# A change to a kernel

A Trainium2 kernel in Tile for eight cores. Each change is traced through the code before it is run; then its result is given, and at the end why.

## The inputs

From the reference program:

~~~python
kernel_name = 'mk_macaron_d1_jaxref_r8_64c3c9'
_drawn_inputs = setup_float32
def setup_float32(seed: int=0):
    np.random.seed(seed)
    _w = jnp.asarray
    def _L0_attn_setup():
        import jax, jax.numpy as jnp
        import numpy as np
        import math
        DIM = 128
        HEADS = 16
        DIM_K = DIM // HEADS
        SEQ = 256
        def _rope_tables(seq_len, dim):
            pos = jnp.arange(seq_len, dtype=jnp.float32)[:, None]
            freqs = jnp.exp(jnp.arange(0, dim, 2, dtype=jnp.float32) * (-math.log(10000.0) / dim))
            ang = pos * freqs
            return (jnp.cos(ang), jnp.sin(ang))
        def _apply_rope(x, cos, sin):
            even = x[..., ::2]
            odd = x[..., 1::2]
            return jnp.concatenate([even * cos - odd * sin, even * sin + odd * cos], axis=-1)
        key = jax.random.key(0)
        ks = jax.random.split(key, 6)
        B, S, D = (2, SEQ, DIM)
        scale = 1.0 / math.sqrt(D)
        return {'x': jax.random.normal(ks[0], (B, S, D), dtype=jnp.float32), 'wq': jax.random.normal(ks[1], (D, D), dtype=jnp.float32) * scale, 'wk': jax.random.normal(ks[2], (D, D), dtype=jnp.float32) * scale, 'wv': jax.random.normal(ks[3], (D, D), dtype=jnp.float32) * scale, 'wo_w': jax.random.normal(ks[4], (D, D), dtype=jnp.float32) * scale, 'wo_b': jax.random.normal(ks[5], (D,), dtype=jnp.float32) * 0.01}
    _L0_attn_in = _L0_attn_setup()
    def _L0_ffn_setup():
        import jax, jax.numpy as jnp
        import numpy as np
        E = 16
        K = 4
        B, S, H, I = (4, 128, 128, 256)
        key = jax.random.key(0)
        k0, k1, k2, k3 = jax.random.split(key, 4)
        scale = 0.02
        return {'hidden_states': jax.random.normal(k0, (B, S, H), jnp.float32), 'router_w': jax.random.normal(k1, (H, E), jnp.float32) * scale, 'router_b': jnp.zeros((E,), jnp.float32), 'w1': jax.random.normal(k2, (E, H, I), jnp.float32) * scale, 'b1': jnp.zeros((E, I), jnp.float32), 'w2': jax.random.normal(k3, (E, I, H), jnp.float32) * scale, 'b2': jnp.zeros((E, H), jnp.float32)}
    _L0_ffn_in = _L0_ffn_setup()
    _d = {'L0_attn_x': _L0_attn_in['x'], 'L0_attn_wq': _L0_attn_in['wq'], 'L0_attn_wk': _L0_attn_in['wk'], 'L0_attn_wv': _L0_attn_in['wv'], 'L0_attn_wo_w': _L0_attn_in['wo_w'], 'L0_attn_wo_b': _L0_attn_in['wo_b'], 'L0_ffn_router_w': _L0_ffn_in['router_w'], 'L0_ffn_router_b': _L0_ffn_in['router_b'], 'L0_ffn_w1': _L0_ffn_in['w1'], 'L0_ffn_b1': _L0_ffn_in['b1'], 'L0_ffn_w2': _L0_ffn_in['w2'], 'L0_ffn_b2': _L0_ffn_in['b2']}
    _x0 = _d['L0_attn_x']
    _d['L0_attn_x'] = jax.random.normal(jax.random.fold_in(jax.random.key(0), 1), (1, 2048, 128), dtype=_x0.dtype)
    del _x0
    return _d
def setup_float32(seed=0):
    import zlib
    import numpy as np
    out = dict(_drawn_inputs(seed))
    spreads = {'L0_ffn_router_b': (0.0, 0.1), 'L0_ffn_b1': (0.0, 0.8), 'L0_ffn_b2': (0.0, 0.1)}
    factors = {'L0_attn_wo_b': 4.698, 'L0_ffn_w1': 2.998, 'L0_ffn_w2': 2.694}
    for name, (base, spread) in spreads.items():
        noise = np.random.default_rng([zlib.crc32(name.encode()), seed]).standard_normal(out[name].shape)
        drawn = base * np.exp(spread * noise) if base else spread * noise
        out[name] = jnp.asarray(drawn.astype(out[name].dtype))
    for name, factor in factors.items():
        out[name] = (out[name] * factor).astype(out[name].dtype)
    return out
def setup_inputs():
    return {k: jnp.asarray(v).astype(jnp.bfloat16) for k, v in setup_float32(0).items()}
~~~

## The kernel

This version passes the check below.

~~~python
import math
import numpy as np
import concourse.bass as bass
from concourse import mybir
BF = mybir.dt.bfloat16
F32 = mybir.dt.float32
U32 = mybir.dt.uint32
ALU = mybir.AluOpType
ACTF = mybir.ActivationFunctionType
AX = mybir.AxisListType
E, I, H = 16, 256, 128
NH, DK = 16, 8
KC = 128 + NH * 9
LIMIT = 70.0
GROUPS = [list(range(8))]
def input_shard_spec():
    return {"L0_attn_x": (None, ("core_a", "core_b", "hbm"), None)}
def _rope_table():
    pos = np.arange(2048, dtype=np.float32)[:, None]
    freqs = np.exp(np.arange(0, 128, 2, dtype=np.float32) * (-math.log(10000.0) / 128)).astype(np.float32)
    ang = (pos * freqs).astype(np.float32)
    cos, sin = np.cos(ang), np.sin(ang)
    out = np.zeros((8, 128, 2, 256), np.float32)
    for r in range(8):
        for t in range(2):
            rows = r * 256 + 2 * np.arange(128) + t
            for half in range(2):
                out[r, half * 64:(half + 1) * 64, 0, t * 128:(t + 1) * 128] = cos[rows].T
                out[r, half * 64:(half + 1) * 64, 1, t * 128:(t + 1) * 128] = sin[rows].T
    return out.reshape(8, 128, 512)
def _consts():
    ident = np.eye(128, dtype=np.float32)
    mask = np.zeros((128, 4), np.float32)
    mask[np.arange(128), (np.arange(128) // 8) % 4] = 1.0
    iota = np.tile(np.arange(16, dtype=np.uint32), (128, 4)).view(np.float32)
    return np.concatenate([ident, mask, iota], axis=1)
def kernel(tc, ins, outs):
    nc = tc.nc
    ET = mybir.EngineType
    x_in = ins["L0_attn_x"]
    rope_dram = nc.inline_tensor(_rope_table(), name="rope_tab")
    const_dram = nc.inline_tensor(_consts(), name="const_tab")
    from contextlib import ExitStack
    with ExitStack() as ctx:
        P = ctx.enter_context(tc.sbuf_pool(name="persist", bufs=1))
        W = ctx.enter_context(tc.sbuf_pool(name="work", bufs=2))
        HB = ctx.enter_context(tc.sbuf_pool(name="hid", bufs=6))
        JB = ctx.enter_context(tc.sbuf_pool(name="hidj", bufs=10))
        SM = ctx.enter_context(tc.sbuf_pool(name="small", bufs=4))
        PB = ctx.enter_context(tc.sbuf_pool(name="probs", bufs=4))
        PSP = ctx.enter_context(tc.psum_pool(name="ps", bufs=1))
        count = [0]
        def bank(b, shape, nm, dt=F32):
            count[0] += 1
            return PSP.tile(shape, dt, name=f"{nm}_{count[0]}", offset=2048 * b)
        x_bf = P.tile([128, 2, H], BF, name="x_bf")
        cst = P.tile([128, 196], F32, name="cst")
        ident = cst[:, 0:128]
        maskj = cst[:, 128:132]
        iota4 = cst[:, 132:196].bitcast(U32).rearrange("p (j e) -> p j e", j=4)
        b1p = P.tile([128, I], BF, name="b1p")
        b1T = P.tile([128, 2, E], F32, name="b1T")
        ind = [P.tile([128, 4, 128], BF, name=f"ind{u}") for u in range(4)]
        warm = P.tile([128, 512], BF, name="warm")
        econ = P.tile([128, 3], F32, name="econ")
        nhalf = P.tile([128, 1], F32, name="nhalf")
        w1 = [P.tile([128, 4, I], BF, name=f"w1_{j}") for j in range(4)]
        w2 = [P.tile([128, 4, I], BF, name=f"w2_{j}") for j in range(4)]
        rw = P.tile([128, E], BF, name="rw")
        rwf = P.tile([128, E], F32, name="rwf")
        identb = P.tile([128, 128], BF, name="identb")
        maskT = P.tile([128, 4, 128], BF, name="maskT")
        rb = P.tile([128, E], BF, name="rb")
        b2r = P.tile([16, H], BF, name="b2r")
        wraw = P.tile([128, 4, 128], BF, name="wraw")
        wob = P.tile([128, H], BF, name="wob")
        rope = P.tile([128, 2, 256], F32, name="rope")
        nc.vector.memset(warm[:], 0.0)
        nc.vector.memset(b1p[:], 0.0)
        nc.gpsimd.memset(nhalf[:], -0.5)
        nc.gpsimd.memset(econ[:], math.e)
        def load_w1(j, eng):
            eng.dma_start(out=w1[j][:], in_=ins["L0_ffn_w1"][4 * j:4 * j + 4, :, :].rearrange("e h i -> h e i"))
        def load_w2(j, eng):
            eng.dma_start(out=w2[j][:], in_=ins["L0_ffn_w2"][4 * j:4 * j + 4, :, :].rearrange("e (p c) h -> p e (c h)", c=2))
        def row(ap, n):
            return ap.rearrange("(o e) -> o e", o=1).broadcast_to([128, n])
        pid = nc.partition_id()
        nc.sync.dma_start(out=x_bf[:], in_=x_in[0, :, :].rearrange("(p t) h -> p t h", t=2))
        nc.scalar.dma_start(out=b1p[0:16, :], in_=ins["L0_ffn_b1"][:, :])
        nc.sync.dma_start(out=cst[:], in_=const_dram[:, :])
        for i, n in enumerate(("wq", "wk", "wv", "wo_w")):
            nc.gpsimd.dma_start(out=wraw[:, i, :], in_=ins["L0_attn_" + n][:, :])
        load_w1(0, nc.sync)
        nc.sync.dma_start(out=rw[:], in_=ins["L0_ffn_router_w"][:, :])
        nc.sync.dma_start(out=rb[:], in_=row(ins["L0_ffn_router_b"][:], E))
        nc.scalar.preload_act_table(ACTF.Gelu)
        load_w1(1, nc.sync)
        load_w1(2, nc.sync)
        load_w2(0, nc.sync)
        nc.sync.dma_start(out=b2r[:], in_=ins["L0_ffn_b2"][:, :])
        load_w1(3, nc.sync)
        load_w2(1, nc.sync)
        load_w2(2, nc.sync)
        load_w2(3, nc.sync)
        nc.vector.tensor_copy(out=identb[:], in_=ident)
        nc.sync.dma_start(out=rope[:].rearrange("p a b -> p (a b)"), in_=rope_dram[bass.ds(pid, 1), :, :].rearrange("o p f -> (o p) f"))
        nc.sync.dma_start(out=wob[:], in_=row(ins["L0_attn_wo_b"][:], H))
        def ind_copy(u):
            nc.scalar.copy(out=ind[u][:], in_=ident[:, 4 * u:4 * u + 4].unsqueeze(2).broadcast_to([128, 4, 128]))
        pool_pid = nc.gpsimd.partition_id()
        pool_slot = [(pool_pid + (i + 1)) % 8 for i in range(7)]
        def warm_up(n, b):
            wps = bank(b, [128, 512], "wps")
            for _ in range(n):
                nc.tensor.matmul(wps[:], lhsT=warm[:, 0:128], rhs=warm[:], start=True, stop=True)
        warm_up(6, 7)
        def ln_stats(src):
            st = SM.tile([128, 6], F32, tag="st", name="st")
            nc.vector.bn_stats(out=st[:], in_=src)
            mv = SM.tile([128, 2], F32, tag="mv", name="mv")
            nc.vector.bn_aggr(out=mv[:], in_=st[:])
            rs = SM.tile([128, 1], F32, tag="rs", name="rs")
            ve = SM.tile([128, 1], F32, tag="ve", name="ve")
            nc.vector.tensor_scalar_add(ve[:], mv[:, 1:2], 1e-5)
            nc.gpsimd.tensor_tensor(out=rs[:], in0=ve[:], in1=nhalf[:], op=ALU.pow)
            return mv, rs
        def ln_apply(src, dst, mv, rs):
            nc.vector.tensor_scalar(out=dst, in0=src, scalar1=mv[:, 0:1], scalar2=rs[:], op0=ALU.subtract, op1=ALU.mult)
        class Moe:
            def __init__(self, t, xs, nm, xT, ps, hps, pos, engs, share=()):
                self.share = share
                self.t, self.xs, self.nm = t, xs, f"{nm}{t}"
                self.ps, self.hps, self.pos = ps, hps, pos
                self.xTf_copy, self.c_copy = engs
                self.hT, self.hp, self.po, self.added, self.pooled = {}, {}, {}, 0, False
                self.xT = xT[:, t * 128:(t + 1) * 128]
                self.acc = [P.tile([128, H], F32, name=f"acc{self.nm}_{k}") for k in range(3)]
            def pre(self):
                mv, rs = ln_stats(self.xs)
                yield
                xn = W.tile([128, H], F32, tag="xn", name="xn")
                ln_apply(self.xs, xn[:], mv, rs)
                ch = bank(self.ps, [128, 512], "ch")
                pt, pl, pc, pb = ch[:, 0:128], ch[:, 128:144], ch[0:16, 144:272], ch[:, 272:400]
                nc.tensor.transpose(out=pt, in_=xn[:], identity=ident)
                nc.vector.tensor_copy(out=self.xT, in_=pt)
                xTf = W.tile([128, H], F32, tag="xTf", name="xTf")
                self.xTf_copy(out=xTf[:], in_=pt)
                yield
                nc.tensor.matmul(pl, lhsT=xTf[:], rhs=rwf[:], start=True, stop=True)
                lg = SM.tile([128, E], F32, tag="lg", name="lg")
                nc.vector.tensor_tensor(out=lg[:], in0=pl, in1=rb[:], op=ALU.add)
                v8 = SM.tile([128, 8], F32, tag="v8", name="v8")
                nc.vector.max(out=v8[:], in_=lg[:])
                z = SM.tile([128, 3], F32, tag="z", name="z")
                nc.vector.tensor_tensor(out=z[:], in0=v8[:, 1:4], in1=v8[:, 0:1].broadcast_to([128, 3]), op=ALU.subtract)
                ez = P.tile([128, 4], F32, name=f"ez{self.nm}")
                nc.gpsimd.memset(ez[:, 0:1], 1.0)
                nc.gpsimd.tensor_tensor(out=ez[:, 1:4], in0=econ[:], in1=z[:], op=ALU.pow)
                i8 = SM.tile([128, 8], U32, tag="i8", name="i8")
                nc.vector.max_index(out=i8[:], in_max=v8[:], in_values=lg[:])
                eq = SM.tile([128, 4, E], F32, tag="eq", name="eq")
                nc.vector.tensor_tensor(out=eq[:], in0=iota4, in1=i8[:, 0:4].unsqueeze(2).broadcast_to([128, 4, E]), op=ALU.is_equal)
                ssum = SM.tile([128, 1], F32, tag="ssum", name="ssum")
                nc.vector.tensor_reduce(out=ssum[:], in_=ez[:], axis=AX.X, op=ALU.add)
                eqw = SM.tile([128, 4, E], F32, tag="eqw", name="eqw")
                nc.vector.tensor_tensor(out=eqw[:], in0=eq[:], in1=ez[:].unsqueeze(2).broadcast_to([128, 4, E]), op=ALU.mult)
                ri = SM.tile([128, 1], F32, tag="ri", name="ri")
                nc.vector.reciprocal(out=ri[:], in_=ssum[:])
                em = SM.tile([128, E], F32, tag="em", name="em")
                nc.vector.tensor_reduce(out=em[:], in_=eqw[:].rearrange("p j e -> p e j"), axis=AX.X, op=ALU.add)
                self.cw = P.tile([128, E], F32, name=f"cw{self.nm}")
                nc.vector.tensor_scalar(out=self.cw[:], in0=em[:], scalar1=ri[:], scalar2=0.5, op0=ALU.mult, op1=ALU.mult)
                yield
                nc.tensor.transpose(out=pc, in_=self.cw[:], identity=ident)
                cT = SM.tile([16, 128], BF, tag="cT", name="cT")
                self.c_copy(out=cT[:], in_=pc)
                yield
                nc.tensor.matmul(pb, lhsT=cT[:], rhs=b2r[:], start=True, stop=True)
                pbS = W.tile([128, H], F32, tag="pbS", name="pbS")
                self.c_copy(out=pbS[:], in_=pb)
                self.pool_add(pbS)
                yield
            def bias(self, u):
                hp = bank(self.hps[u], [128, 2, 4, 128], "hp")
                for c in range(2):
                    nc.tensor.matmul(hp[:, c, :, :], lhsT=b1p[:].rearrange("e (p c) -> e c p", c=2)[:, c, :],
                                     rhs=ind[u][:], start=True, stop=True, skip_group_check=True)
                self.hp[u] = hp
            def l1(self, u):
                if u not in self.hp:
                    self.bias(u)
                hp = self.hp.pop(u)
                for c in range(2):
                    for ee in range(4):
                        wt = w1[u][:, ee, :].rearrange("h (p c) -> h c p", c=2)
                        nc.tensor.matmul(hp[:, c, ee, :], lhsT=wt[:, c, :], rhs=self.xT, start=False, stop=True,
                                         skip_group_check=True)
                hT = HB.tile([128, 2, 4, 128], BF, tag="hT", name="hT")
                nc.scalar.activation(out=hT[:].rearrange("p c e n -> p (c e n)"), in_=hp[:].rearrange("p c e n -> p (c e n)"), func=ACTF.Gelu)
                self.hT[u] = [[hT[:, c, ee, :] for c in range(2)] for ee in range(4)]
            def l2(self, u):
                hT = self.hT.pop(u)
                po = self.po[u] = bank(self.pos[u], [128, 4, H], "po")
                for ee in range(4):
                    for c in range(2):
                        nc.tensor.matmul(po[:, ee, :], lhsT=hT[ee][c], rhs=w2[u][:, ee, c * 128:(c + 1) * 128],
                                         start=(c == 0), stop=(c == 1))
            def pool_add(self, what):
                acc = self.acc[2][:]
                nc.gpsimd.tensor_tensor(out=acc, in0=acc if self.pooled else self.xs, in1=what[:], op=ALU.add)
                self.pooled = True
            def add(self, u):
                po = self.po.pop(u)
                self.added += 1
                for ee in range(4):
                    e = 4 * u + ee
                    cw = self.cw[:, e:e + 1]
                    if ee == 3 and u in self.share:
                        tmp = W.tile([128, H], F32, tag="tmp", name="tmp")
                        nc.scalar.activation(out=tmp[:], in_=po[:, ee, :], func=ACTF.Copy, scale=cw)
                        self.pool_add(tmp)
                        continue
                    acc = self.acc[ee % 2]
                    if self.added == 1 and ee < 2:
                        nc.vector.tensor_scalar(out=acc[:], in0=po[:, ee, :], scalar1=cw, scalar2=None, op0=ALU.mult)
                    else:
                        nc.vector.scalar_tensor_tensor(out=acc[:], in0=po[:, ee, :], scalar=cw, in1=acc[:],
                                                       op0=ALU.mult, op1=ALU.add)
                    if ee == 1 and self.added == 4:
                        nc.vector.tensor_tensor(out=acc[:], in0=acc[:], in1=self.acc[2][:], op=ALU.add)
            def final(self, dst):
                nc.vector.tensor_tensor(out=dst, in0=self.acc[0][:], in1=self.acc[1][:], op=ALU.add)
        def joint(ms, xT, e, b):
            u, ee = e // 4, e % 4
            hp = bank(b, [128, 2, 256], "hj")
            hT = JB.tile([128, 2, 256], BF, tag="hj", name="hj")
            for c in range(2):
                nc.tensor.matmul(hp[:, c, :], lhsT=w1[u][:, ee, :].rearrange("h (p c) -> h c p", c=2)[:, c, :], rhs=xT[:], start=True, stop=True)
            for c in range(2):
                nc.scalar.activation(out=hT[:, c, :], in_=hp[:, c, :], func=ACTF.Gelu, bias=b1T[:, c, e:e + 1])
            for m in ms:
                m.hT.setdefault(u, []).append([hT[:, c, m.t * 128:(m.t + 1) * 128] for c in range(2)])
        def step(g, n=1):
            for _ in range(n):
                next(g, None)
        wT = P.tile([128, 6, 128], BF, name="wT")
        def prep_bias():
            pw = bank(5, [128, 2, 128], "pw", BF)
            for c in range(2):
                nc.tensor.transpose(out=pw[:, c, :], in_=b1p[:].rearrange("e (p c) -> e c p", c=2)[:, c, :], identity=identb[:])
            nc.scalar.copy(out=b1T[:], in_=pw[:, :, 0:E])
        def prep_weights(b):
            pw = bank(b, [128, 4, 128], "pw", BF)
            for i in range(4):
                nc.tensor.transpose(out=pw[:, i, :], in_=wraw[:, i, :], identity=identb[:])
            yield
            for i in range(2):
                pt = pw[:, i, :].rearrange("p (e two) -> p two e", two=2)
                nc.scalar.copy(out=wT[:, 2 * i, :].rearrange("p (two e) -> p two e", two=2), in_=pt)
                nc.scalar.mul(wT[:, 2 * i + 1, 0:64], pt[:, 1, :], -1.0)
                nc.scalar.copy(out=wT[:, 2 * i + 1, 64:128], in_=pt[:, 0, :])
            nc.scalar.copy(out=wT[:, 4:6, :], in_=pw[:, 2:4, :])
            yield
        x1 = [P.tile([128, H], F32, name=f"x1_{t}") for t in range(2)]
        kv_own = [P.tile([128, KC + 2 * t], BF, name=f"kv_own{t}") for t in range(2)]
        kv_rem = [P.tile([128, 8, KC + 2 * t], BF, name=f"kv_rem{t}") for t in range(2)]
        qmax = P.tile([128, 2], F32, name="qmax")
        kv_ord = [[P.tile([128, KC], BF, name=f"kv_ord{t}_{i}") for i in range(7)] for t in range(2)]
        qm = [P.tile([128, 4, 128], BF, name=f"qm{t}") for t in range(2)]
        for t in range(2):
            nc.gpsimd.memset(kv_own[t][:, 128:KC], 1.0)
        def heads(ap, d):
            return ap.rearrange("p (h d) -> p h d", h=NH)
        def qkv(t, cc, qb):
            mv, rs = ln_stats(x1[t][:])
            xn = W.tile([128, H], BF, tag="xnb", name="xnb")
            ln_apply(x1[t][:], xn[:], mv, rs)
            pt = bank(qb[0], [128, 128], "qkvt", BF)[:]
            nc.tensor.transpose(out=pt, in_=xn[:], identity=identb[:])
            xT2 = W.tile([128, H], BF, tag="xT2", name="xT2")
            nc.vector.tensor_copy(out=xT2[:], in_=pt)
            yield
            pk = bank(qb[0], [128, 2, 128], "kps")
            for ab in range(2):
                nc.tensor.matmul(pk[:, ab, :], lhsT=wT[:, 2 + ab, :], rhs=xT2[:], start=True, stop=True)
            t1 = W.tile([128, 2, 128], F32, tag="t1", name="t1")
            nc.vector.tensor_tensor(out=t1[:], in0=pk[:], in1=rope[:, :, t * 128:(t + 1) * 128], op=ALU.mult)
            nc.vector.tensor_tensor(out=kv_own[t][:, 0:128], in0=t1[:, 0, :], in1=t1[:, 1, :], op=ALU.add)
            pv_ = bank(qb[2], [128, 128], "vps")
            nc.tensor.matmul(pv_[:], lhsT=xT2[:], rhs=wT[:, 4, :], start=True, stop=True)
            nc.scalar.copy(out=heads(kv_own[t][:, 128:KC], 9)[:, :, 0:8], in_=heads(pv_[:], 8))
            def q_mm():
                pq = bank(qb[1], [128, 2, 128], "qps")
                for ab in range(2):
                    nc.tensor.matmul(pq[:, ab, :], lhsT=wT[:, ab, :], rhs=xT2[:], start=True, stop=True)
                return pq
            nc.vector.tensor_reduce(out=kv_own[1][:, KC + t:KC + t + 1], in_=kv_own[t][:, 0:128], axis=AX.X, op=ALU.max, apply_absolute_value=True)
            if qb[1] != qb[0]:
                pq = q_mm()
            recv = cc.sems[t]
            inc = cc.remote_dma_broadcast_einops(kv_rem[t][:], kv_own[t][:], remote_sem=recv, repeat="R p f -> S p R f")
            cc.wait_inc(recv, inc, acquire=[kv_rem[t][:]])
            if qb[1] == qb[0]:
                yield
                pq = q_mm()
            t2 = W.tile([128, 2, 128], F32, tag="t2", name="t2")
            nc.vector.tensor_tensor(out=t2[:], in0=pq[:], in1=rope[:, :, t * 128:(t + 1) * 128], op=ALU.mult)
            qT = W.tile([128, 128], BF, tag="qT", name="qT")
            nc.vector.tensor_tensor(out=qT[:], in0=t2[:, 0, :], in1=t2[:, 1, :], op=ALU.add)
            nc.vector.tensor_tensor(out=qm[t][:], in0=qT[:].unsqueeze(1).broadcast_to([128, 4, 128]), in1=maskT[:], op=ALU.mult)
            nc.vector.tensor_reduce(out=qmax[:, t:t + 1], in_=qT[:], axis=AX.X, op=ALU.max, apply_absolute_value=True)
            yield
        def reorder(t):
            for i in range(7):
                nc.gpsimd.tensor_copy(out=kv_ord[t][i][:], in_=kv_rem[t][:, bass.ds(pool_slot[i], 1), 0:KC].rearrange("p o f -> p (o f)"))
        scale = 1.0 / math.sqrt(DK)
        att = [P.tile([128, H], BF, name=f"att{t}") for t in range(2)]
        x2 = [P.tile([128, H], F32, name=f"x2_{t}") for t in range(2)]
        xw = [P.tile([128, H], F32, name=f"xw_{t}") for t in range(2)]
        class Attn:
            lag = []
            turn = 0
            def __init__(self, qt):
                self.qt = qt
                self.pv = bank(4 + qt, [128, NH, 9], "pv")
                self.n = 0
                self.prs = []
            def half(self, src):
                half, kT, vv = self.n % 2, src[:, 0:128], heads(src[:, 128:KC], 9)
                first, last = self.n == 0, self.n == 31
                self.n += 1
                sc = bank((0, 6, 2)[Attn.turn % 3], [128, 2, 4, 128], "sc")
                Attn.turn += 1
                for gg in range(2):
                    g = 2 * half + gg
                    nc.tensor.matmul(sc[:, gg, :, :], lhsT=kT[32 * g:32 * g + 32, :], rhs=qm[self.qt][32 * g:32 * g + 32, :, :], start=True, stop=True)
                pr = PB.tile([128, 8, 128], BF, tag="pr", name="pr")
                self.prs = (self.prs + [pr])[-2:]
                nc.scalar.activation(out=pr[:], in_=sc[:].rearrange("p a b c -> p (a b) c"), func=ACTF.Exp, scale=scale)
                def pv():
                    for hh in range(8):
                        h = 8 * half + hh
                        nc.tensor.matmul(self.pv[:, h, :], lhsT=pr[:, hh, :], rhs=vv[:, h, :], start=(first and hh == 0), stop=(last and hh == 7), skip_group_check=True)
                Attn.lag.append(pv)
                while len(Attn.lag) > 2:
                    Attn.lag.pop(0)()
            @staticmethod
            def drain():
                while Attn.lag:
                    Attn.lag.pop(0)()
        FB = ctx.enter_context(tc.sbuf_pool(name="fallback", bufs=1))
        def unsafe():
            hm = FB.tile([128, NH], F32, name="hm")
            nc.vector.tensor_reduce(out=hm[:], in_=heads(ident, 8), axis=AX.X, op=ALU.add)
            kmax = FB.tile([128, 1], F32, name="kmax")
            nc.vector.tensor_reduce(out=kmax[:], in_=kv_rem[1][:, :, KC:KC + 2], axis=AX.XY, op=ALU.max)
            prod = FB.tile([128, 1], F32, name="prod")
            nc.vector.scalar_tensor_tensor(out=prod[:], in0=qmax[:, 0:1], scalar=qmax[:, 1:2], in1=kmax[:], op0=ALU.max, op1=ALU.mult)
            ps = bank(5, [1, NH], "bound")
            nc.tensor.matmul(ps[:], lhsT=prod[:], rhs=hm[:], start=True, stop=True)
            ok = FB.tile([1, NH], F32, name="ok")
            nc.vector.tensor_scalar(out=ok[:], in0=ps[:], scalar1=LIMIT / scale, scalar2=None, op0=ALU.is_lt)
            safe = FB.tile([1, 1], mybir.dt.int32, name="safe")
            nc.vector.tensor_reduce(out=safe[:], in_=ok[:], axis=AX.X, op=ALU.min)
            return nc.values_load(safe[0:1, 0:1], engines=(ET.PE, ET.DVE, ET.Pool), min_val=0, max_val=1, skip_runtime_bounds_check_because="a minimum of comparison results")
        def fallback(srcs, running):
            for qt in range(2):
                attr = FB.tile([128, H], BF, name=f"attr{qt}")
                for h in range(NH):
                    rows = slice(32 * (h // 4), 32 * (h // 4) + 32)
                    sc = FB.tile([128, 2048], F32, tag="fsc", name="fsc")
                    for c in range(4):
                        ps = bank(5, [128, 4, 128], "fps")
                        for i in range(4):
                            nc.tensor.matmul(ps[:, i, :], lhsT=qm[qt][rows, h % 4, :], rhs=srcs[4 * c + i][rows, 0:128], start=True, stop=True)
                        nc.vector.tensor_copy(out=sc[:, 512 * c:512 * c + 512], in_=ps[:].rearrange("p a b -> p (a b)"))
                    mx = FB.tile([128, 1], F32, tag="fmx", name="fmx")
                    nc.vector.tensor_reduce(out=mx[:], in_=sc[:], axis=AX.X, op=ALU.max)
                    nc.vector.tensor_scalar(out=sc[:], in0=sc[:], scalar1=mx[:], scalar2=scale, op0=ALU.subtract, op1=ALU.mult)
                    pr = FB.tile([128, 2048], BF, tag="fpr", name="fpr")
                    nc.gpsimd.tensor_tensor(out=pr[:], in0=econ[:, 0:1].broadcast_to([128, 2048]), in1=sc[:], op=ALU.pow)
                    pT = FB.tile([128, 16, 128], BF, tag="fpT", name="fpT")
                    for c in range(2):
                        ps = bank(5, [128, 8, 128], "fpt", BF)
                        for i in range(8):
                            nc.tensor.transpose(out=ps[:, i, :], in_=pr[:, 1024 * c + 128 * i:1024 * c + 128 * i + 128], identity=identb[:])
                        nc.vector.tensor_copy(out=pT[:, 8 * c:8 * c + 8, :], in_=ps[:])
                    ps = bank(5, [128, 9], "fpv")
                    for i in range(16):
                        nc.tensor.matmul(ps[:], lhsT=pT[:, i, :], rhs=heads(srcs[i][:, 128:KC], 9)[:, h, :], start=(i == 0), stop=(i == 15))
                    rc = FB.tile([128, 1], F32, tag="frc", name="frc")
                    nc.vector.reciprocal(out=rc[:], in_=ps[:, 8:9])
                    nc.vector.tensor_scalar(out=attr[:, 8 * h:8 * h + 8], in0=ps[:, 0:8], scalar1=rc[:], scalar2=None, op0=ALU.mult)
                ps = bank(5, [128, 256], "fwo")
                pt, po = ps[:, 0:64].bitcast(BF), ps[:, 64:192]
                nc.tensor.transpose(out=pt, in_=attr[:], identity=identb[:])
                aT = FB.tile([128, H], BF, tag="faT", name="faT")
                nc.vector.tensor_copy(out=aT[:], in_=pt)
                nc.tensor.matmul(po, lhsT=aT[:], rhs=wT[:, 5, :], start=True, stop=True)
                nc.vector.tensor_tensor(out=xw[qt][:], in0=po, in1=xw[qt][:], op=ALU.add)
            for src in srcs:
                nc.vector.memset(heads(src[:, 128:KC], 9)[:, :, 0:8], 0.0)
            for qt in range(2):
                nc.vector.memset(qm[qt][:], 0.0)
            for pr in running.prs:
                nc.vector.memset(pr[:], 0.0)
            one = FB.tile([128, 128], BF, name="fone")
            nc.vector.memset(one[:], 1.0)
            nc.tensor.matmul(running.pv[:].rearrange("p h d -> p (h d)"), lhsT=one[:], rhs=srcs[0][:, 128:KC], start=True, stop=False, skip_group_check=True)
        def post(qt, at):
            pv = at.pv
            rc = SM.tile([128, NH], F32, tag="rc", name="rc")
            nc.vector.reciprocal(out=rc[:], in_=pv[:, :, 8])
            nc.vector.tensor_tensor(out=heads(att[qt][:], 8), in0=pv[:, :, 0:8], in1=rc[:].unsqueeze(2).broadcast_to([128, NH, DK]), op=ALU.mult)
            yield
            ps = bank(4 + qt, [128, 512], "wops")
            pt, po = ps[:, 0:64].bitcast(BF), ps[:, 64:192]
            nc.tensor.transpose(out=pt, in_=att[qt][:], identity=identb[:])
            aT = W.tile([128, H], BF, tag="aT", name="aT")
            nc.vector.tensor_copy(out=aT[:], in_=pt)
            yield
            nc.tensor.matmul(po, lhsT=aT[:], rhs=wT[:, 5, :], start=True, stop=True)
            nc.vector.tensor_tensor(out=x2[qt][:], in0=po, in1=xw[qt][:], op=ALU.add)
            yield
        ctx.enter_context(tc.manual_schedule(engines={ET.PE, ET.Activation, ET.Pool, ET.SP}))
        act, dve = nc.scalar.copy, nc.vector.tensor_copy
        xT = P.tile([128, 256], BF, name="xT_a")
        mA = Moe(0, x_bf[:, 0, :], "a", xT, 6, (0, 2, 4), (4, 5, 4, 6), (act, act), share=(1, 2))
        mB = Moe(1, x_bf[:, 1, :], "a", xT, 7, (0, 2, 0), (5, 3, 5, 4), (act, dve))
        gA, gB = mA.pre(), mB.pre()
        both = (mA, mB)
        ind_copy(0)
        step(gA)
        step(gB)
        prep_bias()
        ind_copy(1)
        nc.scalar.copy(out=rwf[:], in_=rw[:])
        ind_copy(2)
        ind_copy(3)
        nc.gpsimd.tensor_copy(out=maskT[:], in_=maskj.unsqueeze(2).broadcast_to([128, 4, 128]))
        mA.bias(0)
        step(gA)
        step(gB)
        mA.l1(0)
        step(gA)
        mA.bias(1)
        mA.l1(1)
        step(gB)
        mA.l1(2)
        joint(both, xT, 12, 0)
        step(gA)
        joint(both, xT, 13, 1)
        joint(both, xT, 14, 2)
        joint(both, xT, 15, 3)
        mA.l2(0)
        mA.add(0)
        mA.l2(1)
        step(gA)
        mA.add(1)
        mB.l1(0)
        mA.l2(2)
        mA.add(2)
        step(gB)
        mA.l2(3)
        mA.add(3)
        mA.final(x1[0][:])
        mB.l1(1)
        step(gB)
        pw = prep_weights(5)
        step(pw)
        step(pw)
        mB.l1(2)
        with tc.collective(replica_groups=GROUPS, shared_outs=[kv_rem[0][:], kv_rem[1][:]], sems=2) as cc:
            qA, qB = qkv(0, cc, (6, 7, 1)), qkv(1, cc, (5, 5, 5))
            mB.l2(3)
            mB.l2(0)
            step(qA)
            mB.l2(1)
            step(qA)
            a0 = Attn(0)
            a0.half(kv_own[0])
            a0.half(kv_own[0])
            mB.add(3)
            mB.l2(2)
            for u in (0, 1, 2):
                mB.add(u)
            reorder(0)
            mB.final(x1[1][:])
            for i in range(7):
                a0.half(kv_ord[0][i])
                a0.half(kv_ord[0][i])
                if i > 2:
                    step(qB)
            reorder(1)
        for t in range(2):
            nc.gpsimd.tensor_tensor(out=xw[t][:], in0=x1[t][:], in1=wob[:], op=ALU.add)
        srcs = [kv_own[0], kv_own[1]] + [kv_ord[t][i] for t in range(2) for i in range(7)]
        a0.half(kv_own[1])
        a0.half(kv_own[1])
        for i in range(7):
            a0.half(kv_ord[1][i])
            a0.half(kv_ord[1][i])
            if i == 1:
                flag = unsafe()
            if i == 3:
                with tc.If(flag < 1):
                    fallback(srcs, a0)
        a1 = Attn(1)
        xT = P.tile([128, 256], BF, name="xT_b")
        mA = Moe(0, x2[0][:], "b", xT, 4, (6, 2, 6, 2), (4, 0, 1, 4), (dve, dve), share=(2,))
        mB = Moe(1, x2[1][:], "b", xT, 5, (6, 2, 6, 2), (0, 1, 4, 0), (dve, act))
        both = (mA, mB)
        def rest(m, t, at):
            yield from post(t, at)
            yield from m.pre()
        rA, rB = rest(mA, 0, a0), rest(mB, 1, a1)
        for i, src in enumerate(srcs):
            a1.half(src)
            a1.half(src)
            if i >= 1:
                step(rA)
        for _ in rA:
            pass
        mA.bias(0)
        Attn.drain()
        y = [P.tile([128, H], BF, name=f"y{t}") for t in range(2)]
        yall = [P.tile([128, 8, H], BF, name=f"yall{t}") for t in range(2)]
        with tc.collective(replica_groups=GROUPS, shared_outs=[yall[0][:], yall[1][:]], sems=2) as cc:
            def send(t):
                inc = cc.remote_dma_broadcast_einops(yall[t][:], y[t][:], remote_sem=cc.sems[t], repeat="R p f -> S p R f")
                cc.wait_inc(cc.sems[t], inc, acquire=[yall[t][:]])
            step(rB)
            mA.l1(0)
            step(rB)
            mA.bias(1)
            step(rB)
            mA.l1(1)
            mA.l2(0)
            step(rB)
            mA.l1(2)
            step(rB)
            mA.l2(1)
            mA.l1(3)
            step(rB)
            mA.add(0)
            mB.l1(0)
            mA.l2(2)
            mA.add(1)
            mA.add(2)
            mB.l1(1)
            mA.l2(3)
            mA.add(3)
            mA.final(y[0][:])
            send(0)
            step(rB)
            mB.l2(0)
            mB.add(0)
            mB.l1(2)
            mB.l2(1)
            mB.add(1)
            step(rB)
            mB.l1(3)
            mB.l2(2)
            mB.add(2)
            mB.l2(3)
            mB.add(3)
            mB.final(y[1][:])
            send(1)
        for t in range(2):
            nc.sync.dma_start(out=outs[0][0, :, :].rearrange("(r p t) h -> t p r h", r=8, t=2)[t], in_=yall[t][:])
~~~

## The check

Each version is built for the chip and then run in the instruction-level simulator with its race detector on. The run must end, and the outputs must be finite and agree with the reference within bounds. A version can fail by a data race, a semaphore race, a deadlock, NaN or inf, wrong values, a read of memory that it has not written, or a refusal by the build. The simulator fills memory that was never written with NaN and refuses most reads of bytes that still belong to an earlier tile. Tile gives a tile its slot at its first write; tiles of one tag take their slots in the order in which the code first writes them, while other ready work may be reordered; a deadlock over slots is found when the kernel is built. The race detector takes semaphore waits and drains, with what follows from them, as order. Queue order serves between TensorE's matmuls and transposes, except in the row-tile case below; on another engine it does not order a compute instruction's write after an earlier compute instruction's read, whatever the distance. It also counts as data races, when nothing orders them, two engines on one PSUM bank and 32-partition quadrant, reads included; two matmuls from different row tiles of one tiling mode into one bank and quadrant; and two Pool instructions in which different Q7 cores both read or both write the same 16 partitions, the cores being counted from each operand's start partition. A wait on an engine's compute instruction covers its earlier compute instructions. Most reads of SBUF or PSUM bytes last written under another tensor's name are refused, padding included.

## Change 1, to the kernel above

~~~diff
--- before.py
+++ after.py
@@ -266,13 +266,24 @@
         x1 = [P.tile([128, H], F32, name=f"x1_{t}") for t in range(2)]
         kv_own = [P.tile([128, KC + 2 * t], BF, name=f"kv_own{t}") for t in range(2)]
         kv_rem = [P.tile([128, 8, KC + 2 * t], BF, name=f"kv_rem{t}") for t in range(2)]
-        qmax = P.tile([128, 2], F32, name="qmax")
+        qmax = P.tile([NH, 1], F32, name="qmax")
         kv_ord = [[P.tile([128, KC], BF, name=f"kv_ord{t}_{i}") for i in range(7)] for t in range(2)]
         qm = [P.tile([128, 4, 128], BF, name=f"qm{t}") for t in range(2)]
         for t in range(2):
             nc.gpsimd.memset(kv_own[t][:, 128:KC], 1.0)
         def heads(ap, d):
             return ap.rearrange("p (h d) -> p h d", h=NH)
+        qTs = []
+        hm = P.tile([128, NH], BF, name="hm")
+        with nc.allow_low_precision("0 and 1"):
+            nc.vector.tensor_reduce(out=hm[:], in_=heads(ident, 8), axis=AX.X, op=ALU.add)
+        def norms(tiles, b, dst):
+            sq = W.tile([128, 2, 128], BF, tag="sq", name="sq")
+            for i in range(2):
+                nc.vector.tensor_tensor(out=sq[:, i, :], in0=tiles[i][:, 0:128], in1=tiles[i][:, 0:128], op=ALU.mult)
+            ps = bank(b, [NH, 256], "norms")
+            nc.tensor.matmul(ps[:], lhsT=hm[:], rhs=sq[:].rearrange("p a b -> p (a b)"), start=True, stop=True)
+            nc.vector.tensor_reduce(out=dst, in_=ps[:], axis=AX.X, op=ALU.max)
         def qkv(t, cc, qb):
             mv, rs = ln_stats(x1[t][:])
             xn = W.tile([128, H], BF, tag="xnb", name="xnb")
@@ -296,7 +307,8 @@
                 for ab in range(2):
                     nc.tensor.matmul(pq[:, ab, :], lhsT=wT[:, ab, :], rhs=xT2[:], start=True, stop=True)
                 return pq
-            nc.vector.tensor_reduce(out=kv_own[1][:, KC + t:KC + t + 1], in_=kv_own[t][:, 0:128], axis=AX.X, op=ALU.max, apply_absolute_value=True)
+            if t == 1:
+                norms([kv_own[0], kv_own[1]], qb[0], kv_own[1][0:NH, KC:KC + 1])
             if qb[1] != qb[0]:
                 pq = q_mm()
             recv = cc.sems[t]
@@ -310,7 +322,9 @@
             qT = W.tile([128, 128], BF, tag="qT", name="qT")
             nc.vector.tensor_tensor(out=qT[:], in0=t2[:, 0, :], in1=t2[:, 1, :], op=ALU.add)
             nc.vector.tensor_tensor(out=qm[t][:], in0=qT[:].unsqueeze(1).broadcast_to([128, 4, 128]), in1=maskT[:], op=ALU.mult)
-            nc.vector.tensor_reduce(out=qmax[:, t:t + 1], in_=qT[:], axis=AX.X, op=ALU.max, apply_absolute_value=True)
+            qTs.append(qT)
+            if t == 1:
+                norms(qTs, qb[0], qmax[:])
             yield
         def reorder(t):
             for i in range(7):
@@ -351,20 +365,18 @@
                 while Attn.lag:
                     Attn.lag.pop(0)()
         FB = ctx.enter_context(tc.sbuf_pool(name="fallback", bufs=1))
-        def unsafe():
-            hm = FB.tile([128, NH], F32, name="hm")
-            nc.vector.tensor_reduce(out=hm[:], in_=heads(ident, 8), axis=AX.X, op=ALU.add)
-            kmax = FB.tile([128, 1], F32, name="kmax")
-            nc.vector.tensor_reduce(out=kmax[:], in_=kv_rem[1][:, :, KC:KC + 2], axis=AX.XY, op=ALU.max)
-            prod = FB.tile([128, 1], F32, name="prod")
-            nc.vector.scalar_tensor_tensor(out=prod[:], in0=qmax[:, 0:1], scalar=qmax[:, 1:2], in1=kmax[:], op0=ALU.max, op1=ALU.mult)
-            ps = bank(5, [1, NH], "bound")
-            nc.tensor.matmul(ps[:], lhsT=prod[:], rhs=hm[:], start=True, stop=True)
-            ok = FB.tile([1, NH], F32, name="ok")
-            nc.vector.tensor_scalar(out=ok[:], in0=ps[:], scalar1=LIMIT / scale, scalar2=None, op0=ALU.is_lt)
+        def safe_heads():
+            kmax = FB.tile([NH, 1], F32, name="kmax")
+            nc.vector.tensor_reduce(out=kmax[:], in_=kv_rem[1][0:NH, :, KC:KC + 1], axis=AX.XY, op=ALU.max)
+            ok = FB.tile([NH, 1], F32, name="ok")
+            nc.vector.tensor_scalar(out=ok[:], in0=kmax[:], scalar1=qmax[:], scalar2=(LIMIT / scale) ** 2, op0=ALU.mult, op1=ALU.is_lt)
+            one = FB.tile([NH, 1], F32, name="one")
+            nc.vector.memset(one[:], 1.0)
+            ps = bank(5, [1, 1], "safe")
+            nc.tensor.matmul(ps[:], lhsT=ok[:], rhs=one[:], start=True, stop=True)
             safe = FB.tile([1, 1], mybir.dt.int32, name="safe")
-            nc.vector.tensor_reduce(out=safe[:], in_=ok[:], axis=AX.X, op=ALU.min)
-            return nc.values_load(safe[0:1, 0:1], engines=(ET.PE, ET.DVE, ET.Pool), min_val=0, max_val=1, skip_runtime_bounds_check_because="a minimum of comparison results")
+            nc.vector.tensor_copy(out=safe[:], in_=ps[:])
+            return nc.values_load(safe[0:1, 0:1], engines=(ET.PE, ET.DVE, ET.Pool), min_val=0, max_val=NH, skip_runtime_bounds_check_because="a count of heads")
         def fallback(srcs, running):
             for qt in range(2):
                 attr = FB.tile([128, H], BF, name=f"attr{qt}")
@@ -503,9 +515,9 @@
             a0.half(kv_ord[1][i])
             a0.half(kv_ord[1][i])
             if i == 1:
-                flag = unsafe()
+                safe = safe_heads()
             if i == 3:
-                with tc.If(flag < 1):
+                with tc.If(safe < NH):
                     fallback(srcs, a0)
         a1 = Attn(1)
         xT = P.tile([128, 256], BF, name="xT_b")
~~~

### Trace

1. The diff, hunk by hunk.
   - `qmax` goes from `[128, 2]` to `[NH, 1]` F32. New are the `hm` tile (persist, `[128, 16]` BF), the `qTs` list and `norms`, which uses work tag `sq` (two slots of 512 bytes) and a `[16, 256]` F32 PSUM tile in bank `b`.
   - In `qkv`, the `[128, 1]` maximum into column `KC + t` of `kv_own[1]`, made at both t, is replaced by one `norms` call at t = 1 into `kv_own[1][0:NH, KC:KC + 1]`.
   - The write of `qmax[:, t:t + 1]` is replaced by `qTs.append(qT)` and, at t = 1, `norms(qTs, qb[0], qmax[:])`.
   - `unsafe` becomes `safe_heads`: `kmax`, `ok`, `one`, a `[1, 1]` PSUM tile in bank 5, and a count instead of a minimum.
   - The call site tests `safe < NH` instead of `flag < 1`.

2. `hm`: `heads(ident, 8)` is `[128, 16, 8]`, reduced over X to `[128, 16]`. Its entry (p, h) is 1 when p // 8 == h. Is a BF sum refused? It stands inside `nc.allow_low_precision("0 and 1")`, and the values are exact. `ident` is `cst[:, 0:128]`, filled by a DMA emitted earlier. Closed.

3. Operands of `norms`. `sq` is BF `[128, 2, 128]`, and both halves are written before the matmul. The matmul has lhsT `[128, 16]`, rhs `[128, 256]` and output `[16, 256]` F32: 1024 bytes in a 2 KiB bank, all written with `start=True`. The reduction has one PSUM input on VectorE, which the Trainium skill's PSUM page allows. Its output is SBUF BF or F32 of 16 rows at partition 0. The operation is a maximum, so nothing accumulates in low precision. Legal.

4. Lifetimes. `qTs[0]` is a `qT` from pool `work`, with two slots. The trips t = 0 and t = 1 take one each and no third `qT` exists, so the read of `qTs[0]` at t = 1 meets live bytes. `sq` has two allocations on two slots. `kv_own[0][:, 0:128]` was written in the second step of `qA`, before `qB` starts. Closed.

5. Bank 5 at t = 1, with `qb = (5, 5, 5)`. The tiles in order are `qkvt`, `kps`, `vps`, `norms`, `qps`, `norms`. Could PE block on a release issued behind it? `norms` waits for the Activation copy of `vps`, already emitted. `qps` waits for the DVE reduction of the first `norms`. The second `norms` waits for `t2`, which reads `qps`. Each release depends on earlier work only, and Tile orders accesses within a bank. At i = 3 to 6, four `step(qB)` calls cover the three yields, so the second `norms` is emitted before `reorder(1)`. `a0.pv` is in bank 4, and scores use 0, 6, 2 plus the following bank. No cycle and no shared bank.

6. `safe_heads`. `kmax` reduces `kv_rem[1][0:16, :, KC:KC + 1]`, 16 rows by 8 ranks, and the write of exactly those sixteen values per rank is in step 3. `ok` uses the pointer `qmax[:]` `[16, 1]` F32 and an immediate second scalar. `one` is memset. The matmul contracts 16 rows into `[1, 1]`, and the copy to int32 gives an integer 0 to 16, matching `max_val=NH`. Bank 5 is free after the second `norms`, and `Attn(1)` takes it later. Closed.

7. Is the test correct in value? By Cauchy–Schwarz |q·k| is at most the product of the norms, and the test is max‖q‖² · max‖k‖² < (70/scale)² = 198² ≈ 39200. Normalised x with weights of 1/sqrt(128) gives q and k elements near unit variance, so squared norms over 8 elements stay around a few tens and products around a thousand. All 16 heads should pass, and the fallback is skipped as before. BF rounding is far below that margin.

8. Now the bytes that are sent. `kv_own[1]` is `[128, KC + 2]`, since its width expression `KC + 2 * t` is unchanged; KC = 128 + 144 = 272, so it has columns 0 to 273. The writers before the broadcast are:
   - `nc.gpsimd.memset(kv_own[t][:, 128:KC], 1.0)`: columns 128 to 271, all rows;
   - the rope sum: columns 0 to 127, all rows;
   - the `vps` copy: within 128 to 271;
   - `norms(..., kv_own[1][0:NH, KC:KC + 1])`: column 272, rows 0 to 15.

   Before the change, the two removed reductions (t = 0 and t = 1) wrote columns 272 and 273 on all 128 rows. Who now writes column 272 on rows 16 to 127, and column 273 on any row? No printed line does.

9. Who reads them? `cc.remote_dma_broadcast_einops(kv_rem[t][:], kv_own[t][:], ...)` with t = 1 takes the whole `kv_own[1][:]`: 274 columns on 128 partitions. It therefore reads 112 elements of column 272 and 128 of column 273 that were never written, which is 480 bytes. This is unconditional and happens on every core.

10. Does anything downstream use them? `reorder(1)` reads `0:KC`, and `kmax` reads rows 0 to 15 of column 272 alone. The two `half(kv_own[1])` calls in each `Attn` read `0:128` and `128:KC`. The copied fill would not reach an output, so wrong values or NaN in `outs` do not follow. The check, however, names a read of memory that the version has not written as a failure by itself, and the source read of a DMA is such a read.

11. The t = 0 broadcast: `kv_own[0]` has width 272 and all its columns are written. Nothing is lost there. The old column `KC + 0` was written into `kv_own[1]` and not into `kv_own[0]`.

12. Semaphores: `cc.sems[t]` and `wait_inc` are untouched, and the removed reductions carried no explicit wait. Space grows by about 1 KiB in `work`, while the fallback pool loses small tiles; that is negligible.

13. Weighing. The arithmetic, banks, slots and operand rules close. The broadcast of `kv_own[1][:]` over bytes left unwritten by the removed reductions is certain on every schedule, and it comes before `safe_heads`. The expected failure is the uninitialised read at the second broadcast. What remains for a pass is a simulator that lets a DMA carry unwritten fill, since no consumer looks at it.

Verdict before the run: it reads memory that it has not written, or goes out of bounds (chance of passing: 10 in 100).

### Result

The version read memory that it had not written, or went out of bounds.

~~~text
concourse.bass_interp.WorkerFailure: Worker process crashed during simulation: 1 (exit code 1), 2 (exit code 1), 3 (exit code 1), 4 (exit code 1), 5 (exit code 1), 6 (exit code 1), 7 (exit code 1), 8 (exit code 1)
Worker 1 raised RuntimeError: Attempt to read data for sbuf tensor kv_own1_189 (id: 38) accessed memory that's partially uninitialized
(The other workers' errors are in this exception's `raised`, and on stderr.)
~~~

## Trying a fix

Steps 8 and 9 found this fault. The message's `kv_own1_189` is `kv_own[1]`, sent whole at t = 1. After change 1, column 272 on rows 16 to 127 and all of column 273 have no writer. A repair can write them before the broadcast; widening the existing Pool memset does so without touching the transfer or the new norms.

~~~diff
--- before.py
+++ after.py
@@ -271,5 +271,5 @@
         qm = [P.tile([128, 4, 128], BF, name=f"qm{t}") for t in range(2)]
         for t in range(2):
-            nc.gpsimd.memset(kv_own[t][:, 128:KC], 1.0)
+            nc.gpsimd.memset(kv_own[t][:, 128:KC + 2 * t], 1.0)
         def heads(ap, d):
             return ap.rearrange("p (h d) -> p h d", h=NH)
~~~

The memset now covers columns 128 to 273 of `kv_own[1]`, and the rope sum covers 0 to 127, so every sent byte is written. `norms` later overwrites column 272 on rows 0 to 15, and Tile orders that write after the memset. The ones elsewhere in columns 272 and 273 are never read after arrival. No space or semaphore count changes. What remains is a second fault behind the first, in the bank 5 sequence or `safe_heads`, neither reached by a completed run. Chance of passing: 88 in 100.

The patched version passed the check.

The pass confirms that widening the memset defines every byte sent at t = 1, and that nothing hidden behind the fault fails the check; the patched version was not run on a chip. It cures the unwritten read and gives up no part of the change: `norms` and `safe_heads` stay. Column 273 is still allocated and sent although nothing reads it on arrival; narrowing both buffers was not tried.

## Why change 1 failed

The rule comes from the check: most reads of memory that the version has not written fail, whether or not a consumer uses the bytes. Before the change, the two reductions into `kv_own[1][:, KC + t:KC + t + 1]` protected the broadcast, since at t = 0 and t = 1 they filled both spare columns on all 128 partitions. On a chip (not run) the stale bytes would travel too, but no later instruction reads them, so only the checker objects.

The trace in hindsight. The forecast before the run was right. Steps 8 and 9 decided it, by listing the writers of `kv_own[1]` by column and row and setting them against the range sent; step 10 rightly found no consumer of the missing bytes. Step 7 estimates the norms from the input distribution, not from a computed bound. The result settles the doubt left in step 13: the simulator does refuse an unwritten source even though no later instruction looks at the bytes. The pass of the patched version, which keeps `norms` and `safe_heads`, agrees with the closings of steps 2 to 6; it does not show whether the fallback was skipped.

To carry over. When a change shrinks or removes writes into a buffer, list the remaining writers by column and by partition and compare them with the full range that each later read or transfer takes.
